# A change to a kernel

A Trainium2 kernel in Tile. Each change is traced through the code before it is run; then its result is given, and at the end why.

## The inputs

From the reference program:

~~~python
kernel_name = 'mk_macaron_d4_jaxref_r8_7e680e'
~~~

The reference program's inputs, by name, type and shape:

~~~text
L0_attn_x: float32 [4, 1024, 128]
L0_attn_Wq: float32 [128, 128]
L0_attn_Wk: float32 [128, 128]
L0_attn_Wv: float32 [128, 128]
L0_attn_Wfc: float32 [128, 128]
L0_ffn_router_w: float32 [8, 128]
L0_ffn_w1: float32 [8, 512, 128]
L0_ffn_b1: float32 [8, 512]
L0_ffn_w2: float32 [8, 128, 512]
L0_ffn_b2: float32 [8, 128]
L1_attn_w_qkv: float32 [128, 384]
L1_attn_w_out: float32 [128, 128]
L1_attn_b_out: float32 [128]
L1_ffn_w_gate: int32 [384, 128]
L1_ffn_w_up: int32 [384, 128]
L1_ffn_w_down: int32 [128, 384]
L2_attn_Wq: float32 [128, 128]
L2_attn_bq: float32 [128]
L2_attn_Wk: float32 [128, 128]
L2_attn_bk: float32 [128]
L2_attn_Wv: float32 [128, 128]
L2_attn_bv: float32 [128]
L2_attn_gamma: float32 []
L2_ffn_router_w: float32 [128, 8]
L2_ffn_router_b: float32 [8]
L2_ffn_w1: float32 [8, 128, 512]
L2_ffn_b1: float32 [8, 512]
L2_ffn_w2: float32 [8, 512, 128]
L2_ffn_b2: float32 [8, 128]
L3_attn_time_maa_x: float32 [128]
L3_attn_time_maa_w: float32 [128]
L3_attn_time_maa_k: float32 [128]
L3_attn_time_maa_v: float32 [128]
L3_attn_time_maa_r: float32 [128]
L3_attn_time_maa_g: float32 [128]
L3_attn_time_maa_w1: float32 [128, 160]
L3_attn_time_maa_w2: float32 [5, 32, 128]
L3_attn_time_decay: float32 [128]
L3_attn_time_decay_w1: float32 [128, 64]
L3_attn_time_decay_w2: float32 [64, 128]
L3_attn_time_faaaa: float32 [16, 8]
L3_attn_W_r: float32 [128, 128]
L3_attn_W_k: float32 [128, 128]
L3_attn_W_v: float32 [128, 128]
L3_attn_W_g: float32 [128, 128]
L3_attn_W_o: float32 [128, 128]
L3_attn_ln_gamma: float32 [128]
L3_attn_ln_beta: float32 [128]
L3_ffn_W_r: float32 [128, 128]
L3_ffn_W_k: float32 [128, 128]
L3_ffn_W_v: float32 [128, 128]
L3_ffn_mu_r: float32 [128]
L3_ffn_mu_k: float32 [128]
~~~

## The kernel

This version passes the check below. Parts that the changes do not touch are left out, as marked.

~~~python
# ... lines 1 to 5 stand in the diff
from concourse import mybir
from concourse._compat import with_exitstack
F32 = mybir.dt.float32
F32R = mybir.dt.float32r
I32 = mybir.dt.int32
BF16 = mybir.dt.bfloat16
AF = mybir.ActivationFunctionType
ALU = mybir.AluOpType
AX = mybir.AxisListType
P = 128
B, S, D = 4, 1024, 128
NH, HD = 16, 8
NE, FC = 8, 4
NT = S // P
HALF = 512
# ... lines 21 to 25 left out
MOE_W = 2 * FC * P + FC + D
HIDC = 3
RING = 4
# ... lines 29 to 34 left out
    for _, a in items:
# ... lines 36 to 41 left out
def _where(items):
    at, out = 0, {}
    for name, a in items:
        shape = np.shape(a)
# ... lines 46 to 54 left out
    c0 = [
        ("ident", np.eye(P, dtype=f)),
        ("mean", np.full((P, P), 1.0 / P, f)),
        ("rev", np.broadcast_to((8 - n8).astype(f), (P, 8))),
        ("below", (p[:, None] < p[None, :]).astype(f)),
        ("ones", np.ones((P, P), f)),
# ... lines 61 to 75 left out
    sin, cos = np.sin(angles).astype(f), np.cos(angles).astype(f)
    sign = np.where(dd < HD // 2, -1.0, 1.0).astype(f)
    c1 = [
        ("cos", cos.T[dd // 2]),
        ("sin", sin.T[dd // 2] * sign[:, None]),
    ]
# ... lines 82 to 84 left out
    h, turned = p // HD, np.arange(2)[None, :, None]
# ... lines 86 to 99 left out
def _packs(i):
    bc = np.broadcast_to
# ... lines 102 to 108 left out
    l0a = [
        ("wqkv", np.concatenate([i["L0_attn_Wq"].T, i["L0_attn_Wk"].T, wv], 1)),
        ("wfc", i["L0_attn_Wfc"].T),
    ]
# ... lines 113 to 118 left out
    turned = [2 * d + 1 if d < HD // 2 else 2 * d - HD for d in range(HD)]
    heads = lambda w, order: w.reshape(P, NH, HD)[..., order].reshape(P, D)
    straight = list(range(HD))
    l1a = [
        ("wq", heads(w[:, :D], straight)),
        ("wqt", heads(w[:, :D], turned)),
        ("wk", heads(w[:, D : 2 * D], straight)),
        ("wkt", heads(w[:, D : 2 * D], turned)),
        ("wv", w[:, 2 * D :]),
# ... lines 128 to 152 left out
    at = np.arange(P)
# ... lines 154 to 167 left out
        ("wo", a["W_o"][turn]),
        ("lng", _col(a["ln_gamma"][turn])),
        ("lnb", _col(a["ln_beta"][turn])),
    ]
    return {
        **_constants(),
# ... lines 174 to 183 stand in the diff
        self.n = 0
    def name(self, s):
# ... lines 186 to 194 stand in the diff
        self.nc.tensor.transpose(out, column.to_broadcast([P, P]), self.c0["ident"])
    def load(self, name, pool=None, tag=None, pieces=1):
        src = self.packs[name]
        n = src.shape[1]
        sb = self.t(pool or self.wpool, [P, n], tag or name, dtype=src.dtype)
        step = n // pieces
        for i in range(pieces):
            c = slice(i * step, n if i == pieces - 1 else (i + 1) * step)
            (self.nc.sync if i % 2 == 0 else self.nc.gpsimd).dma_start(out=sb[:, c], in_=src[:, c])
        parts = {}
        for part, (at, size, shape) in self.where[name].items():
            v = sb[: shape[0], at : at + size]
            if len(shape) == 3:
                v = v.rearrange("p (a b) -> p a b", b=shape[2])
            parts[part] = v
        return parts
    def add_half(self, b, c, o):
        X = self.X[b]
# ... lines 213 to 219 left out
    def scales(self, pool, wp, sq, tag, tiles=NT):
        n = min(P, HALF // tiles)
        var = self.t(pool, [P, tiles, n], "bank")
        for i in range(tiles):
            self.mm(var[:, i, :], sq[:, i * P : (i + 1) * P], self.c0["mean"][:, 0:n])
        var = var[:, :, 0]
        std = self.t(wp, [P, tiles], tag + "std")
        self.nc.scalar.activation(std, var, AF.Sqrt, bias=self.eps_ln)
# ... lines 228 to 230 left out
    def route(self, ps, wp, m, batches, out):
        nc, c0 = self.nc, self.c0
# ... lines 233 to 235 left out
        blocks = blocks_of(gt)
        column = c0["column"][:, 0:blocks]
        one = lambda shape, tag, dtype=F32: self.t(wp, shape, tag, dtype, bufs=1)
        kept = lambda shape, tag, dtype=F32: self.t(wp, shape, tag + mark, dtype, bufs=1)
        bank = lambda shape: self.t(ps, list(shape), "bank")
        rows = self.tc.dram_tile([gt * P, D], F32, name=self.name("rows"))
        L = one([P, gt, NE], "g_l")
        for n, b in enumerate(batches):
            X = self.X[b]
# ... lines 245 to 267 left out
        full = [P, gt, NE]
        small = lambda tag: one([P, gt, 1], tag)
        wide = lambda a: a.to_broadcast(full)
        rev = wide(c0["rev"].unsqueeze(1))
        pick = one([P, 2, gt, NE], "g_pick")
        at = one(full, "g_at")
# ... lines 274 to 289 left out
        flat = taken.rearrange("p e i -> p (e i)")
# ... lines 291 to 293 left out
        tiles = counts[:, 1, :]
        upto = one([P, NE, gt], "g_upto")
        v.tensor_tensor_scan(upto.rearrange("p e i -> p (e i)"), c0["ones"][:, 0 : NE * gt], tiles, 0.0, ALU.mult, ALU.add)
        of = one([P, NE, 1], "g_of")
        v.tensor_reduce(of, tiles.rearrange("p (e i) -> p e i", i=gt), AX.X, ALU.add)
        sq = [P, NE, gt]
        cmp = one(sq, "g_cmp")
        v.tensor_tensor(cmp, of.to_broadcast(sq), c0["full"][:, 0:gt].unsqueeze(1).to_broadcast(sq), ALU.is_gt)
        nb = one([P, NE, 1], "g_nb")
        v.tensor_reduce(nb, cmp, AX.X, ALU.add)
        ends = one([P, NE, 1], "g_ends")
# ... lines 305 to 314 left out
        slot = one([P, 2 * gt, 1], "g_slot", I32)
# ... lines 316 to 320 left out
        lane, col = one([P, 2 * gt, 1], "g_lane"), one([P, 2 * gt, 1], "g_col")
# ... lines 322 to 325 left out
        past = one(sh, "g_past")
# ... lines 327 to 332 left out
        expert = kept([1, blocks, 1], "g_expert", I32)
# ... lines 334 to 338 left out
        v.tensor_scalar(cols[:, :, 0, :], at_col, c0["place"], None, ALU.mult)
        v.tensor_tensor(cols[:, :, 1, :], at_col, c0["tile"][:, 0 : 2 * gt].unsqueeze(2).to_broadcast(sh), ALU.mult)
        yield 3
        held = bank((P, 2, blocks))
        for q in range(2 * gt // 4):
            sh = [P, 4, P]
            lanes = self.t(wp, sh, "g_lanes", BF16)
# ... lines 346 to 356 left out
        source = kept([P, blocks], "g_source", U32)
        v.scalar_tensor_tensor(source, w, 0.0, far, ALU.max, ALU.subtract)
        v.scalar_tensor_tensor(far, w, -0.5, c0[f"spare{len(batches)}"], ALU.is_lt, ALU.mult)
        target = kept([P, blocks], "g_target", U32)
        v.tensor_tensor(target, w, far, ALU.add)
        e = small("g_e")
        v.tensor_tensor(e, m1, m2, ALU.subtract)
        nc.scalar.activation(e, e, AF.Tanh, scale=0.5)
        p1, p2 = (self.t(self.res, [P, gt, 1], tag + mark) for tag in ("g_p1", "g_p2"))
        v.tensor_scalar(p1, e, 0.5, 0.5, ALU.mult, ALU.add)
        v.tensor_scalar(p2, e, -0.5, 0.5, ALU.mult, ALU.add)
# ... lines 368 to 374 stand in the diff
        rows, source, target, expert = (plan[k] for k in ("rows", "source", "target", "expert"))
        res = plan["res"] = self.tc.dram_tile([2 * gt * P + blocks * P, D], F32, name=self.name("res"))
        group = self.name("scatter")
        at = lambda ap: bass.IndirectOffsetOnAxis(ap=ap, axis=0)
# ... lines 379 to 390 stand in the diff
            )
            tp = bank((P, P))
            nc.tensor.transpose(tp, xg, self.c0["ident"])
            x = self.t(wp, [P, P], "e_x", bufs=3)
            (nc.scalar.copy if aside else nc.vector.tensor_copy)(x, tp)
            return k, w, x
# ... lines 397 to 403 left out
        def down(k, w, h):
            o = bank((P, D))
            if aside:
                self.mm(o, self.c0["ones"][0:1, :], w[0:1, MOE_W - D :], stop=False)
# ... lines 408 to 410 left out
                    start=fc == 0 and not aside, stop=fc == FC - 1,
                )
            return k, w, o
        def leave(k, w, o):
            y = self.t(wp, [P, D], "e_y", bufs=6)
            if aside:
# ... lines 417 to 427 stand in the diff
                leave(*held[2])
            following = fetch(k) if k < blocks else None
            held = [following, *[step(*x) if x else None for step, x in zip((up, down), held)]]
            yield 2.6 if k < blocks else 1
    def combine(self, ps, wp, batches, b, plan):
        nc = self.nc
        gt = len(batches) * NT
# ... lines 435 to 438 left out
        for c in range(2):
            y.append(self.t(wp, [P, NT, D], f"c_y{c}", bufs=1))
# ... lines 441 to 453 left out
    def l0_attn(self, ps, wp, m, b):
        nc = self.nc
        v = nc.vector
        X = self.X[b]
        scale = 1.0 / math.sqrt(HD)
        bank = lambda shape=(P, HALF): self.t(ps, list(shape), "bank")
        sq = self.t(wp, [P, S], "sq", bufs=1)
        for h in range(2):
            c = slice(h * HALF, (h + 1) * HALF)
            cen = bank()
            self.mm(cen, self.c0["center"], X[:, c])
            nc.scalar.activation(sq[:, c], cen, AF.Square)
        r = self.scales(ps, wp, sq, "a")
        yield 4
# ... lines 468 to 474 stand in the diff
        qkvs = [projected(i) for i in range(QT)]
        def weighed(n):
            sc = self.t(wp, [P, QT, NH, NH], "sc")
            for j in range(QT):
                qkv = qkvs[QT * n + j]
                q = qkv[:, 0, :].rearrange("p (h d) -> p h d", d=HD)
                k = qkv[:, 1, :].rearrange("p (t d) -> p t d", d=HD)
                sh = [P, NH, NH, HD]
                pr = self.t(wp, sh, "prod")
                v.tensor_tensor(pr, q.unsqueeze(2).to_broadcast(sh), k.unsqueeze(1).to_broadcast(sh), ALU.mult)
                v.tensor_reduce(sc[:, j], pr, AX.X, ALU.add)
                if len(qkvs) < NT:
                    qkvs.append(projected(len(qkvs)))
                yield 4.6
            rows = [P, QT * NH, NH]
            flat = sc.rearrange("p a h t -> p (a h) t")
# ... lines 491 to 496 left out
        def summed(n):
# ... lines 498 to 503 left out
            for j in range(QT):
                values = qkvs[QT * n + j][:, 2, :].rearrange("p (d t) -> p d t", d=HD)
# ... lines 506 to 510 left out
            flat = o.rearrange("p a h d -> p (a h) d")
# ... lines 512 to 526 left out
        last = summed(1)
# ... lines 528 to 533 left out
    def l1_weights(self):
        nc = self.nc
        with self.tc.tile_pool(name="l1int", bufs=1) as ip:
            raw = self.load("l1f", ip)
            out = {}
            for k, r in raw.items():
                out[k] = self.t(self.wpool, [P, HIDC, P], f"l1f_{k}")
                flat = r if len(r.shape) == 2 else r.rearrange("p a b -> p (a b)")
# ... lines 542 to 545 left out
    def l1_ffn(self, ps, wp, m, b):
        nc, c0 = self.nc, self.c0
        X = self.X[b]
        bank = lambda shape=(P, HALF): self.t(ps, list(shape), "bank")
        halves = [slice(h * HALF, (h + 1) * HALF) for h in range(2)]
        sq, xc = self.t(wp, [P, S], "sq", bufs=1), self.t(wp, [P, S], "xc", bufs=1)
        for c in halves:
            cen = bank()
# ... lines 554 to 558 left out
        for hf, c in enumerate(halves):
            bc = bank((P, 4, P))
# ... lines 561 to 563 left out
            xn = self.t(wp, [P, HALF], "xn", bufs=1)
            nc.vector.tensor_tensor(xn, xc[:, c], bc.rearrange("p i t -> p (i t)"), ALU.mult)
            h = self.t(wp, [P, HIDC, HALF], "h", bufs=1)
            for i in range(HIDC):
                g = bank()
                self.mm(g, m["wg"][:, i, :], xn)
                s = self.t(wp, [P, HALF], "s")
                nc.scalar.activation(s, g, AF.Silu)
                u = bank()
                self.mm(u, m["wu"][:, i, :], xn)
                nc.vector.tensor_tensor(h[:, i, :], s, u, ALU.mult)
                yield 2
            o = bank()
            for i in range(HIDC):
                self.mm(o, m["wd"][:, i, :], h[:, i, :], start=i == 0, stop=i == HIDC - 1)
            self.add_half(b, c, o)
            yield 3
    def l1_rings(self, pool):
# ... lines 582 to 588 stand in the diff
            fill.memset(z, 0.0)
        fill.memset(self.ring["one"][0].bitcast(F32), 1.0)
# ... lines 591 to 638 stand in the diff
            vp = bank((P, 4, D))
            for i in range(4):
                self.mm(vp[:, i, :], xn[:, i * P : (i + 1) * P], m["wv"])
            nc.scalar.copy(self.ring["vd"][b % 2][:, 4 * hf : 4 * hf + 4, :], vp)
            yield 2
    def l1_spread(self, n):
        b, g4 = n // 4, n % 4
        for i, to in enumerate(("qz", "kz")):
            rows = self.stacks[b][i][4 * g4 : 4 * g4 + 4].rearrange("h a d s -> (h a d) s")
            self.nc.sync.dma_start(out=self.ring[to][n % RING].bitcast(F32), in_=rows)
    def l1_attn(self, m, c1, f):
        nc = self.nc
        scale = HD ** -0.5
        LEAD = 11
        v = nc.vector
# ... lines 654 to 660 stand in the diff
            enter(self.tc.manual_schedule(engines={PE}))
            two = lambda shape=(P, S): self.t(p1, list(shape), "two")
            qz, kz, tops, (ones,) = (self.ring[tag] for tag in ("qz", "kz", "top", "one"))
            va = [self.t(wp, [P, NT, 4, 32], f"va{i}", bufs=1) for i in range(RING)]
            ons = {}
            def values_of(n):
                b, g4 = n // 4, n % 4
                nc.gpsimd.tensor_copy(
                    va[n % RING][:, :, :, 1 : 1 + HD],
                    self.ring["vd"][b % 2][:, :, 32 * g4 : 32 * g4 + 32].rearrange("p t (h d) -> p t h d", d=HD),
                )
            def greatest(unit, pair, nm):
                n, (c, it, h) = unit // 16, (unit // 8, unit % 8 // 2, unit % 2)
                at = (c % 2 * 4 + it) * P
                s = two((P, 2, HALF))
                for j in range(2):
                    rows = slice(64 * pair + 32 * j, 64 * pair + 32 * j + 32)
# ... lines 678 to 693 left out
            def scores(unit, pair, sh, es):
                n, jt, at = unit // 16, unit % 8, unit // 8 % 2 * HALF
                rows = [slice(32 * g, 32 * g + 32) for g in (2 * pair, 2 * pair + 1)]
# ... lines 697 to 704 left out
            def values(unit, o, es, half):
                n, jt = unit // 16, unit % 8
                c = slice(half * HALF // 2, (half + 1) * HALF // 2)
                for g in range(4):
                    self.mm(
                        o[32 * g : 32 * g + 32, c], va[n % RING][:, jt, g, :], es[g][:, c],
                        start=jt == 0 and half == 0, stop=jt == NT - 1 and half == 1,
                    )
            def normalized(chunk, o):
# ... lines 714 to 733 left out
                if g4 == 3:
# ... lines 735 to 747 left out
                    X = self.X[b]
# ... lines 749 to 769 left out
            def feed(b, hf):
# ... lines 771 to 773 left out
                cen, sq, xc = bank(), one("f_sq"), one("f_xc")
# ... lines 775 to 778 left out
                var = bank((P, 4, P))
                for i in range(4):
                    self.mm(var[:, i, :], sq[:, i * P : (i + 1) * P], self.c0["mean"])
                var = var[:, :, 0]
# ... lines 783 to 786 left out
                bc, xn, hs = bank(), one("f_xn"), []
# ... lines 788 to 803 left out
                for i in range(HIDC):
                    self.mm(o, f["wd"][:, i, :], hs[i], start=i == 0, stop=i == HIDC - 1)
                v.scalar_tensor_tensor(X[:, c], o, 0.25, X[:, c], ALU.mult, ALU.add)
                yield
            def chain(*parts):
                for first, part in parts:
                    while at < first:
                        yield
                    for _ in part:
                        yield
                        yield
# ... lines 815 to 821 stand in the diff
            for n in range(RING):
                values_of(n)
            units = B * 4 * 16
            running, nms, shs, pending, o = [chain(*coming)], {}, {}, None, None
            for k in range(units + LEAD + 1):
                at = k
                first = k if k < units else None
                second = k - LEAD if 0 <= k - LEAD < units else None
                if k % 16 == 2 and RING <= k // 16 + 1 < 4 * B:
                    self.l1_spread(k // 16 + 1)
                    values_of(k // 16 + 1)
                if k == 1:
                    running.append(chain(*late))
# ... lines 835 to 859 left out
        one = lambda shape, tag: self.t(wp, shape, tag, bufs=1)
# ... lines 861 to 876 left out
        nc, c0 = self.nc, self.c0
        v = nc.vector
        bank = lambda shape=(P, HALF): self.t(ps, list(shape), "bank")
        one = lambda tag, shape=(P, HALF): self.t(wp, list(shape), tag, bufs=1)
        cen = bank()
        self.mm(cen, c0["center"], X)
        sq, xc, xn, k = (one(tag) for tag in ("sq", "xc", "xn", "k"))
# ... lines 884 to 887 left out
        bc = bank((P, 4, P))
# ... lines 889 to 899 left out
    def l2_attn(self, ps, wp, m, decay, b):
        nc = self.nc
        v = nc.vector
        X = self.X[b]
        gp, G, grow = decay
        bank = lambda shape=(P, HALF): self.t(ps, list(shape), "bank")
# ... lines 906 to 945 left out
        nc, c0 = self.nc, self.c0
        x = self.X[b][:, h * HALF : (h + 1) * HALF]
        cen = self.t(ps, [P, HALF], "bank")
        self.mm(cen, c0["center"], x)
        sq, xc = self.t(tmp, [P, HALF], "n_sq"), self.t(tmp, [P, HALF], "n_xc")
        nc.scalar.activation(sq, cen, AF.Square)
        nc.scalar.copy(xc, cen)
        var = self.t(ps, [P, 4, P], "bank")
        for i in range(4):
            self.mm(var[:, i, :], sq[:, i * P : (i + 1) * P], c0["mean"])
        var = var[:, :, 0]
        std, r = self.t(tmp, [P, 4], "n_std"), self.t(tmp, [P, 4], "n_r")
        nc.scalar.activation(std, var, AF.Sqrt, bias=self.eps_ln)
        nc.vector.reciprocal(r, std)
        bc = self.t(ps, [P, 4, P], "bank")
        for i in range(4):
            self.spread(bc[:, i, :], r[:, i : i + 1])
        xn = self.t(wp, [P, HALF + 1], "xn", bufs=3)
# ... lines 964 to 981 left out
    def l3_ffn(self, ps, tmp, wp, m, b, h, seen):
        nc = self.nc
        bank = lambda: self.t(ps, [P, HALF], "bank")
        one = lambda tag: self.t(wp, [P, HALF], tag, bufs=1)
        X = self.X[b][:, h * HALF : (h + 1) * HALF]
        xn = seen[h] = self.normed(ps, tmp, wp, b, h, seen[h - 1] if h else None)
# ... lines 988 to 1011 left out
    def together(self, matmuls, after=None):
        order = mybir.DependencyInfo(mybir.DependencyClass.NoSync, mybir.DependencyReason.DATA)
        for out, lhsT, rhs, start, stop in reversed(matmuls):
            i = self.nc.tensor.matmul(out, lhsT, rhs, start=start, stop=stop).ins
            if after is not None:
                self.tc.add_manual_dep(i, after.name, order, reason="side by side")
# ... lines 1018 to 1022 left out
        bank = lambda shape=(P, HALF): self.t(ps, list(shape), "bank")
        one = lambda tag, rows=P, bufs=1: self.t(wp, [rows, HALF], tag, bufs=bufs)
        xn = seen[h] = self.normed(ps, tmp, wp, b, h, seen[h - 1] if h else None)
# ... lines 1026 to 1066 left out
        act(wdec, wdec, AF.Exp, scale=-1.0)
# ... lines 1068 to 1085 left out
        held = []
# ... lines 1087 to 1120 left out
    def l3_finish(self, ps, wp, m, c3, b, h, given):
# ... lines 1122 to 1124 left out
        bank = lambda shape=(P, HALF): self.t(ps, list(shape), "bank")
        X = self.X[b][:, h * HALF : (h + 1) * HALF]
        cen = bank()
        self.mm(cen, c3["gcenter"], y)
        sq, yc = self.t(wp, [P, HALF], "t1", bufs=1), self.t(wp, [P, HALF], "t2", bufs=1)
        act(sq, cen, AF.Square)
        nc.scalar.copy(yc, cen)
        var = bank((P, 4, P))
        for i in range(4):
            self.mm(var[:, i, :], sq[:, i * P : (i + 1) * P], c3["gmean"])
        var = var[:, :, 0:NH]
        std, rs = self.t(wp, [P, 4, NH], "gstd"), self.t(wp, [P, 4, NH], "grs")
        act(std, var, AF.Sqrt, bias=self.eps_gn)
        v.reciprocal(rs, std)
        wide = self.t(wp, [P, 4, HD, NH], "t3", bufs=1)
        nc.scalar.copy(wide, rs.unsqueeze(2).to_broadcast([P, 4, HD, NH]))
        yield 5
        bc = bank((P, 4, P))
        for i in range(4):
            nc.tensor.transpose(bc[:, i, :], wide[:, i].rearrange("p j h -> p (j h)"), self.c0["ident"])
        v.tensor_tensor(yc, yc, bc.rearrange("p i t -> p (i t)"), ALU.mult)
        v.tensor_tensor(yc, yc, g, ALU.mult)
        o = bank()
        self.mm(o, m["olnb"], g, stop=False)
        self.mm(o, m["olng"], yc, start=False)
# ... lines 1150 to 1156 stand in the diff
                enter(self.psum(name, n)) for name, n in (("l3wave", 2), ("l3acc", 1), ("l3tail", 2), ("l3prep", 3))
            )
            tmp, *front = (enter(sb(name, side="right")) for name in ("l3tmp", "l3even", "l3odd"))
            rec, *end = (enter(sb(name)) for name in ("l3rec", "l3ends0", "l3ends1"))
            given, carries, seen = {}, {}, {}
            start = lambda f, *a: lambda: f(*a)
            units = [(b + i, h) for b in range(0, B, 2) for h in range(2) for i in range(2)]
            fronts, recs, ends = ([], []), [], ([], [])
            for b, h in units:
                u = f"{b}{h}"
                mine = given[b, h] = {}
                wp, wend = front[b % 2], end[b % 2]
                s = [seen.setdefault((b, i), {}) for i in range(3)]
# ... lines 1170 to 1179 left out
    def lanes(self, *lanes):
        lanes = [list(lane) for lane in lanes]
        clock, active, done = [0.0] * len(lanes), [None] * len(lanes), set()
        while any(lanes) or any(active):
            ready = []
            for n, lane in enumerate(lanes):
                if active[n] is None and lane and done.issuperset(lane[0][1]):
                    name, _, start = lane.pop(0)
                    active[n] = (name, start())
                    clock[n] = max(clock[n], min([clock[o] for o in range(len(lanes)) if o != n and active[o]] or [0]))
                if active[n]:
                    ready.append((clock[n], n))
            _, n = min(ready)
            cost = next(active[n][1], None)
            if cost is None:
                done.add(active[n][0])
                active[n] = None
            else:
                clock[n] += cost
    def macaron(self, name, moe, func, groups, marks, more, late=()):
        weights, (side, main), wp = self.packs[name + "m"], (self.side, self.main), self.fp
        plans = {}
        def plan(n, group):
            return plans.setdefault((n, group), {"mark": marks[n, group]})
        def route(n, group, *after, ps=side):
            return f"route{n}{group[0]}", after, lambda: self.route(ps, wp, moe, group, plan(n, group))
        def experts(n, group):
            names = (f"route{n}{group[0]}",)
            return f"experts{n}{group[0]}", names, lambda: self.experts(main, wp, weights, func, group, plan(n, group))
        def combine(n, group):
            for b in group:
                if (n, b) in late:
                    self.late[b] = plan(n, group)
                    continue
                yield f"combine{n}{b}", (f"experts{n}{group[0]}",), lambda b=b: self.combine(side, wp, group, b, plan(n, group))
# ... lines 1215 to 1246 stand in the diff
        self.macaron("l0", moe, AF.Gelu, groups, marks, more, [(1, B - 1)])
    def layer2(self, moe, m, right, enter, ffn):
        A, Z = (0, 1), (2, 3)
        side, main = self.side, self.main
        decay = self.l2_decay(side, enter(right, "l2d"), m, self.c2)
        early = right.enter_context(ExitStack())
        pf = [enter(early, f"l1f1{i}") for i in range(2)]
        pa = []
        def swap():
            early.close()
            pa.extend(enter(right, f"l2a{i}") for i in range(2))
            yield 0
        def more(route):
            first = lambda b: (f"first{b}", (), ffn(pf[b % 2], (side, main)[b % 2] if b < 2 else side, b))
            attn = lambda b: (f"middle{b}", (f"combine0{b}", "swap"), lambda: self.l2_attn(side, pa[b % 2], m, decay, b))
            return (
                [first(0), first(2), attn(0), attn(2)],
                [first(1), first(3), ("swap", ("first2",), swap), attn(1), attn(3)],
                [
                    route(0, A, "first0", "first1", ps=main), route(0, Z, "first2", "first3"),
                    route(1, A, "middle0", "middle1", "combine01"), route(1, Z, "middle2", "middle3", "combine03"),
                ],
            )
        marks = {(0, A): "_0", (0, Z): "_1", (1, A): "_0", (1, Z): "_1"}
        self.macaron("l2", moe, AF.Relu, ([A, Z], [A, Z]), marks, more)
    def run(self, stages):
        nc = self.nc
        self.X, self.ring, self.rings, self.late, self.stacks = [], {}, ExitStack(), {}, {}
        self.c0 = self.load("c0")
        for b in range(B):
            X = self.t(self.res, [P, S], f"x{b}")
            nc.sync.dma_start(out=X, in_=self.x[:, b * S : (b + 1) * S])
            self.X.append(X)
        self.eps_ln = self.t(self.res, [P, 1], "eps_ln")
# ... lines 1281 to 1286 stand in the diff
        }
        tags = {"l1a": "attn_w", "l3a": "attn_w", "c1": "attn_c", "c2": "attn_c", "c3": "attn_c"}
        have = {}
        def weights(name):
# ... lines 1291 to 1303 stand in the diff
                    nc.scalar.copy(moe["both"][:, P:], self.centered(moe["rw"], NE))
                    with ExitStack() as right:
                        enter = lambda stack, name, bufs=2, side="right": stack.enter_context(sb(name, bufs, side=side))
                        m = dict(weights(name + "a"))
                        ffn = lambda wp, ps, b: lambda: self.l1_ffn(ps, wp, weights("l1f"), b)
                        if name == "l2":
                            self.c2 = weights("c2")
                        if name == "l0":
                            self.layer0(moe, m, right, enter, ffn, weights("l1a"), weights("c1"))
                        else:
                            self.layer2(moe, m, right, enter, ffn)
            elif name == "l1_attn":
# ... lines 1316 to 1333 left out
        return nc.dram_tensor(name, a.shape, mybir.dt.from_np(a.dtype), kind="ExternalInput").ap()
    x = given("in_x_dram", np.ascontiguousarray(inputs["L0_attn_x"].reshape(B * S, D).T))
    for name, items in _packs(inputs).items():
# ... lines 1337 to 1348 left out
~~~

## The check

Each version is built for the chip and then run in the instruction-level simulator with its race detector on. The run must end, and the outputs must be finite and agree with the reference within bounds. A version can fail by a data race, a semaphore race, a deadlock, NaN or inf, wrong values, a read of memory that it has not written, or a refusal by the build. The simulator fills memory that was never written with NaN and refuses most reads of bytes that still belong to an earlier tile. Tile gives a tile its slot at its first write; tiles of one tag take their slots in the order in which the code first writes them, while other ready work may be reordered; a deadlock over slots is found when the kernel is built.

## Change 1, to the kernel above

~~~diff
--- before.py
+++ after.py
@@ -1,5 +1,6 @@
 import math
-from contextlib import ExitStack
+from collections import deque
+from contextlib import ExitStack, contextmanager
 import numpy as np
 import concourse.bass as bass
 import concourse.tile as tile
@@ -174,10 +175,220 @@
         "l0m": l0m, "l0s": l0s, "l0a": l0a, "l1f": l1f, "l1a": l1a,
         "l2m": l2m, "l2s": l2s, "l2a": l2a, "l3f": l3f, "l3a": l3a,
     }
+TABLES = {
+    AF.Exp: ("exp",), AF.Gelu: ("gelu",), AF.Sqrt: ("sqrt",), AF.Silu: ("silu",), AF.Sigmoid: ("sigmoid",),
+    AF.Tanh: ("gelu", "exp", "silu", "sigmoid"),
+}
+class Note:
+    __slots__ = (
+        "engine", "play", "reads", "writes", "busy", "lag", "bytes", "tables", "also", "before", "after", "left", "weight",
+        "at", "end", "opens", "uses", "group",
+    )
+class Score:
+    ENGINES = {"tensor": "PE", "vector": "DVE", "scalar": "Activation", "gpsimd": "Pool", "sync": "SP"}
+    class Voice:
+        def __init__(self, score, engine):
+            self.score, self.engine = score, engine
+        def __getattr__(self, op):
+            return lambda *a, **k: self.score.note(self.engine, op, a, k)
+    def __init__(self, tc, bufs):
+        self.tc, self.nc, self.bufs = tc, tc.nc, bufs
+        self.notes, self.tiles, self.history, self.loose = [], {}, {}, None
+        for engine in self.ENGINES:
+            setattr(self, engine, self.Voice(self, engine))
+    def tile(self, t, pool, tag, bufs):
+        self.tiles[t.tensor.name] = ((pool.name, tag), bufs or self.bufs[pool.name], t.space == bass.MemoryType.PSUM)
+    @contextmanager
+    def allow_low_precision(self, why):
+        self.loose = why
+        yield
+        self.loose = None
+    @staticmethod
+    def place(a):
+        pattern, size, name = [list(x) for x in a.ap], mybir.dt.size(a.dtype), a.tensor.name
+        if a.space == bass.MemoryType.DRAM:
+            last = a.offset + sum(step * (n - 1) for step, n in pattern)
+            return name, 0, 1, a.offset * size, (last + 1) * size
+        row, col = divmod(a.offset, pattern[0][0]) if pattern[0][0] else (0, a.offset)
+        last = col + sum(step * (n - 1) for step, n in pattern[1:])
+        return name, row, row + pattern[0][1], col * size, (last + 1) * size
+    @staticmethod
+    def width(a):
+        return math.prod(n for _, n in list(a.ap)[1:])
+    def note(self, engine, op, a, k):
+        flat = [*a, *k.values()]
+        flat += [x.ap for x in flat if isinstance(x, bass.IndirectOffsetOnAxis)]
+        aps = [x for x in flat if isinstance(x, bass.AP)]
+        out = k["out"] if "out" in k else a[0]
+        wrote = [out] + [k[x] for x in ("accum_out",) if x in k]
+        loose, call = self.loose, getattr(getattr(self.nc, engine), op)
+        def play():
+            if loose is None:
+                return call(*a, **k)
+            with self.nc.allow_low_precision(loose):
+                return call(*a, **k)
+        n = max(self.width(x) for x in aps if x.space != bass.MemoryType.DRAM)
+        tables = TABLES.get(k.get("func", a[2] if op == "activation" and len(a) > 2 else None), ())
+        moved = 0
+        if "dma" in op:
+            moved = P * max(self.width(x) for x in aps if x is not out or out.space != bass.MemoryType.DRAM) * 4
+            busy, lag = (1.05, 3.2) if engine == "gpsimd" else (0.45, 2.2)
+        elif engine == "tensor":
+            n, lag = self.width(out), 0.24
+            full = mybir.dt.size(aps[-1].dtype) == 4
+            busy = 0.00087 * n if op == "transpose" else max(0.13, 0.00175 * n) if full else max(0.07, 0.0005 * n)
+        elif engine == "vector":
+            busy, lag = (0.2 + 0.0063 * n if op == "reciprocal" else 0.2 + 0.00104 * n), 0.06
+        elif engine == "scalar":
+            busy, lag = 0.3 + 0.2 * ("accum_out" in k) + max(0.0, 0.0009 * (n - 128)) + 0.1 * (op == "activation"), 0.06
+        else:
+            busy, lag = 0.15 + (0.0026 if "tensor_tensor" in op else 0.001) * n, 0.1
+        return self.add(engine, play, [x for x in aps if all(x is not w for w in wrote)], wrote, busy, lag, moved, tables)
+    def add(self, engine, play, reads, writes, busy, lag, moved=0, tables=(), group=None):
+        note = Note()
+        note.engine, note.play, note.busy, note.lag, note.bytes, note.tables = engine, play, busy, lag, moved, tables
+        note.before, note.after, note.opens, note.uses, note.group = {}, [], [], set(), group
+        for aps, kind in ((reads, "r"), (writes, "w")):
+            for a in aps:
+                name, *box = self.place(a)
+                if name in self.tiles:
+                    note.uses.add(name)
+                past = self.history.setdefault(name, [])
+                for other, was, its, its_group in past:
+                    if (kind == "w" or was == "w") and other is not note and not (group and group == its_group):
+                        if box[0] < its[1] and its[0] < box[1] and box[2] < its[3] and its[2] < box[3]:
+                            note.before[id(other)] = other
+                if kind == "w" and not group:
+                    past[:] = [
+                        x for x in past
+                        if x[0] is note or not (box[0] <= x[2][0] and x[2][1] <= box[1] and box[2] <= x[2][2] and x[2][3] <= box[3])
+                    ]
+                past.append((note, kind, box, group))
+        self.notes.append(note)
+        return note
+    def order(self):
+        notes = self.notes
+        for i, x in enumerate(notes):
+            x.at, x.end = i, None
+        users, turns, free = {}, {}, {}
+        for x in notes:
+            for name in x.uses:
+                if name not in users:
+                    kind, bufs, bank = self.tiles[name]
+                    turns.setdefault((kind, bufs, bank), []).append(name)
+                    if bank:
+                        x.opens.append(name)
+                        free.setdefault(kind, [0.0] * bufs)
+                users.setdefault(name, []).append(x)
+        for (_, bufs, bank), names in turns.items():
+            for one, other in () if bank else zip(names, names[bufs:]):
+                for y in users[one]:
+                    for x in users[other]:
+                        if x.at < y.at:
+                            raise RuntimeError(f"{other} begins before {one} ends")
+                        if id(y) not in x.before:
+                            x.before[id(y)] = y
+        for x in notes:
+            x.left = len(x.before)
+            for y in x.before.values():
+                y.after.append(x)
+        for x in reversed(notes):
+            x.weight = x.busy + x.lag + x.bytes * 3e-6 + max((y.weight for y in x.after), default=0.0)
+        queue = {kind: deque(names) for (kind, _, bank), names in turns.items() if bank}
+        left = {name: len(users[name]) for names in queue.values() for name in names}
+        last = dict.fromkeys(left, 0.0)
+        alone = set()
+        def needs(name):
+            if name in alone:
+                return False
+            seen, stack = set(), list(users[name])
+            while stack:
+                x = stack.pop()
+                if id(x) in seen or x.end is not None:
+                    continue
+                seen.add(id(x))
+                if any(o != name for o in x.opens):
+                    return True
+                stack.extend(x.before.values())
+            alone.add(name)
+            return False
+        def room(x):
+            when = 0.0
+            for name in x.opens:
+                kind = self.tiles[name][0]
+                if not free[kind] or queue[kind][0] != name and needs(name):
+                    return None
+                when = max(when, min(free[kind]))
+            return when
+        clock = dict.fromkeys(self.ENGINES, 0.0)
+        ready = {e: [] for e in self.ENGINES}
+        since = {}
+        wire, table, out = 0.0, None, []
+        def arrive(x):
+            since[id(x)] = max((y.end for y in x.before.values()), default=0.0)
+            ready[x.engine].append(x)
+        for x in notes:
+            if not x.left:
+                arrive(x)
+        while len(out) < len(notes):
+            best = None
+            for e, xs in ready.items():
+                found = []
+                for x in xs:
+                    when = room(x)
+                    if when is not None:
+                        found.append((max(since[id(x)], when), x))
+                if not found:
+                    continue
+                start = max(clock[e], min(t for t, _ in found))
+                if best is None or start < best[0]:
+                    best = start, e, found
+            start, e, found = best
+            now = [x for t, x in found if t <= start + 0.02]
+            x = max(now, key=lambda x: x.weight)
+            if e == "scalar" and x.tables and table not in x.tables:
+                same = [y for y in now if not y.tables or table in y.tables]
+                if same:
+                    y = max(same, key=lambda y: y.weight)
+                    x = y if y.weight > x.weight - 12.0 else x
+            ready[e].remove(x)
+            busy = x.busy
+            if x.tables and table not in x.tables:
+                busy, table = busy + 1.3, x.tables[0]
+            clock[e] = start + busy
+            x.end = start + busy + x.lag
+            if x.bytes:
+                wire = max(wire, start + busy) + x.bytes * 3e-6
+                x.end = wire + x.lag
+            for name in x.opens:
+                kind = self.tiles[name][0]
+                free[kind].remove(min(free[kind]))
+                queue[kind].remove(name)
+            for name in x.uses & left.keys():
+                left[name] -= 1
+                last[name] = max(last[name], x.end)
+                if not left[name]:
+                    free[self.tiles[name][0]].append(last[name])
+            out.append(x)
+            for y in x.after:
+                y.left -= 1
+                if not y.left:
+                    arrive(y)
+        return out
+    def play(self, spare):
+        engines, before = {getattr(mybir.EngineType, e) for e in self.ENGINES.values()}, None
+        with self.tc.manual_schedule(engines=engines):
+            for x in self.order():
+                if x.group and before == x.group:
+                    self.nc.gpsimd.memset(spare, 0.0)
+                if x.engine == "gpsimd":
+                    before = x.group
+                x.play()
 class Macaron:
     def __init__(self, ctx, tc, x, out, packs, where):
         self.tc, self.nc = tc, tc.nc
         self.x, self.out, self.packs, self.where = x, out, packs, where
+        self.bufs, self.score = {"res": 1, "weights": 1}, None
         pool = lambda name, bufs, **k: ctx.enter_context(tc.tile_pool(name=name, bufs=bufs, **k))
         self.res = pool("res", 1)
         self.wpool = pool("weights", 1)
@@ -186,9 +397,24 @@
         self.n += 1
         return f"{s}_{self.n}"
     def t(self, pool, shape, tag, dtype=F32, **k):
-        return pool.tile(shape, dtype, tag=tag, name=self.name(tag), **k)
+        tile = pool.tile(shape, dtype, tag=tag, name=self.name(tag), **k)
+        if self.score:
+            self.score.tile(tile, pool, tag, k.get("bufs"))
+        return tile
     def psum(self, name, bufs):
-        return self.tc.tile_pool(name=self.name(name), bufs=bufs, space=bass.MemoryType.PSUM, reuse_waits="tile")
+        name = self.name(name)
+        self.bufs[name] = bufs
+        return self.tc.tile_pool(name=name, bufs=bufs, space=bass.MemoryType.PSUM, reuse_waits="tile")
+    def sb(self, name, bufs=2, **k):
+        self.bufs[name] = bufs
+        return self.tc.tile_pool(name=name, bufs=bufs, reuse_waits="tile", **k)
+    @contextmanager
+    def scored(self):
+        self.score = self.nc = Score(self.tc, self.bufs)
+        yield
+        self.nc = self.tc.nc
+        self.score.play(self.idle)
+        self.score = None
     def mm(self, out, lhsT, rhs, start=True, stop=True):
         self.nc.tensor.matmul(out, lhsT, rhs, start=start, stop=stop)
     def spread(self, out, column):
@@ -368,7 +594,7 @@
         out.update(rows=rows, source=source, target=target, expert=expert, p1=p1, p2=p2)
         yield 2
     def experts(self, ps, wp, weights, func, batches, plan):
-        nc = self.nc
+        nc, real = self.nc, self.tc.nc
         gt = len(batches) * NT
         blocks = blocks_of(gt)
         SP = mybir.EngineType.SP
@@ -379,12 +605,17 @@
         bank = lambda shape: self.t(ps, list(shape), "bank")
         aside = func == AF.Gelu
         def fetch(k):
-            e = nc.values_load(
-                expert[0:1, k, :], engines=[SP], min_val=0, max_val=NE - 1,
-                skip_runtime_bounds_check_because="a count of 8 flags, at most 7",
-            )
             w = self.t(wp, [P, MOE_W], "e_w", bufs=5)
-            nc.sync.dma_start(out=w, in_=weights[:, bass.ds(e * MOE_W, MOE_W)])
+            def load():
+                e = real.values_load(
+                    expert[0:1, k, :], engines=[SP], min_val=0, max_val=NE - 1,
+                    skip_runtime_bounds_check_because="a count of 8 flags, at most 7",
+                )
+                return real.sync.dma_start(out=w, in_=weights[:, bass.ds(e * MOE_W, MOE_W)])
+            if self.score:
+                self.score.add("sync", load, [expert[0:1, k, :]], [w], 0.85, 2.2, P * MOE_W * 4)
+            else:
+                load()
             xg = self.t(wp, [P, D], "e_xg", bufs=6)
             nc.gpsimd.indirect_dma_start(
                 out=xg, out_offset=None, in_=rows[:, :], in_offset=at(source[:, k : k + 1])
@@ -417,11 +648,16 @@
                 nc.scalar.copy(y, o)
             else:
                 nc.vector.tensor_tensor(y, o, w[:, MOE_W - D :], ALU.add)
-            ins = nc.gpsimd.indirect_dma_start(
-                out=res[:, :], out_offset=at(target[:, k : k + 1]), in_=y, in_offset=None
-            )
-            self.tc.declare_no_dep(ins.ins, group=group, reason="the slots of a group have rows of their own")
-            self.tc.add_to_no_dep_group(group, ins.ins)
+            def scatter():
+                ins = real.gpsimd.indirect_dma_start(
+                    out=res[:, :], out_offset=at(target[:, k : k + 1]), in_=y, in_offset=None
+                )
+                self.tc.declare_no_dep(ins.ins, group=group, reason="the slots of a group have rows of their own")
+                self.tc.add_to_no_dep_group(group, ins.ins)
+            if self.score:
+                self.score.add("gpsimd", scatter, [y, target[:, k : k + 1]], [res[:, :]], 1.05, 3.2, P * D * 4, group=group)
+            else:
+                scatter()
         held = [None] * 3
         for k in range(blocks + 3):
             if held[2]:
@@ -468,7 +704,7 @@
         def projected(i):
             pq = bank((P, 3 * D))
             self.mm(pq, X[:, i * P : (i + 1) * P], m["wqkvc"])
-            qkv = self.t(wp, [P, 3, D], "qkv", bufs=9)
+            qkv = self.t(wp, [P, 3, D], "qkv", bufs=8)
             nc.scalar.mul(qkv.rearrange("p a b -> p (a b)"), pq, r[:, i : i + 1])
             return qkv
         QT = 4
@@ -582,7 +818,6 @@
         fill = self.nc.gpsimd
         for tag, n, shape, dtype in (
             ("qz", RING, [P, S], F32R), ("kz", RING, [P, S], F32R), ("top", 2, [P, 4, 4, 32], F32), ("one", 1, [P, P], F32R),
-            ("vd", 2, [P, NT, D], F32),
         ):
             self.ring[tag] = [self.t(pool, shape, f"{tag}{i}", dtype) for i in range(n)]
         for z in self.ring["top"]:
@@ -591,48 +826,43 @@
     def l1_prepare(self, ps, tag, wp, m, c1, b):
         nc, c0 = self.nc, self.c0
         v = nc.vector
-        e = v if b == 0 else nc.gpsimd
         bank = lambda shape=(P, HALF): self.t(ps, list(shape), tag)
-        one = lambda tag, bufs=1, dtype=F32: self.t(wp, [P, HALF], tag, dtype, bufs=bufs)
+        wide = lambda tag: self.t(wp, [P, S], tag, bufs=1)
         halves = [slice(h * HALF, (h + 1) * HALF) for h in range(2)]
-        sqs, xcs = [], []
+        sq, xc = wide("sq"), wide("xc")
         for c in halves:
             cen = bank()
             self.mm(cen, c0["center"], self.X[b][:, c])
-            sq, xc = one("p_sq", 2), one("p_xc", 2)
-            nc.scalar.activation(sq, cen, AF.Square)
-            nc.scalar.copy(xc, cen)
-            sqs.append(sq)
-            xcs.append(xc)
+            nc.scalar.activation(sq[:, c], cen, AF.Square)
+            nc.scalar.copy(xc[:, c], cen)
             yield 2
         var = bank((P, NT, HALF // NT))
         for i in range(NT):
-            self.mm(var[:, i, :], sqs[i // 4][:, i % 4 * P : (i % 4 + 1) * P], c0["mean"][:, 0 : HALF // NT])
+            self.mm(var[:, i, :], sq[:, i * P : (i + 1) * P], c0["mean"][:, 0 : HALF // NT])
         std, r = self.t(wp, [P, NT], "p_std"), self.t(wp, [P, NT], "p_r")
         nc.scalar.activation(std, var[:, :, 0], AF.Sqrt, bias=self.eps_ln)
         v.reciprocal(r, std)
         yield 3
         stacks = self.stacks[b] = [self.tc.dram_tile([NH, 4, HD, S], F32, name=self.name("stack")) for _ in range(2)]
         for hf, c in enumerate(halves):
-            bc, xn = bank(), one("p_xn")
+            bc, xn = bank(), self.t(wp, [P, HALF], "xn", bufs=1)
             for i in range(4):
                 self.spread(bc[:, i * P : (i + 1) * P], r[:, 4 * hf + i : 4 * hf + i + 1])
-            v.tensor_tensor(xn, xcs[hf], bc, ALU.mult)
+            v.tensor_tensor(xn, xc[:, c], bc, ALU.mult)
             yield 2
             for stack, w, order in zip(stacks, "qk", ((0, 1, 0, 1), (0, 1, 1, 0))):
-                t1, t2 = one("rot1"), one("rot2")
-                o = bank()
-                self.mm(o, m["w" + w], xn)
-                v.tensor_tensor(t1, c1["cos"][:, c], o, ALU.mult)
-                yield 2
-                o = bank()
-                self.mm(o, m[f"w{w}t"], xn)
-                v.tensor_tensor(t2, c1["sin"][:, c], o, ALU.mult)
-                whole = one("whole")
-                nc.gpsimd.tensor_tensor(whole, t1, t2, ALU.add)
-                parts = [one(f"half{i}", 1, F32R) for i in range(2)]
-                e.tensor_copy(parts[0], whole)
-                e.tensor_tensor(parts[1], whole, parts[0].bitcast(F32), ALU.subtract)
+                turned = self.t(wp, [P, HIDC, HALF], "h", bufs=1)
+                for i, (of, by) in enumerate(((w, "cos"), (w + "t", "sin"))):
+                    o = bank()
+                    self.mm(o, m["w" + of], xn)
+                    v.tensor_tensor(turned[:, i, :], c1[by][:, c], o, ALU.mult)
+                    if i == 0:
+                        yield 2
+                whole = turned[:, 2, :]
+                nc.gpsimd.tensor_tensor(whole, turned[:, 0, :], turned[:, 1, :], ALU.add)
+                parts = [self.t(wp, [P, HALF], "s", F32R, bufs=2) for _ in range(2)]
+                nc.gpsimd.tensor_copy(parts[0], whole)
+                nc.gpsimd.tensor_tensor(parts[1], whole, parts[0].bitcast(F32), ALU.subtract)
                 for at, i in enumerate(order):
                     nc.sync.dma_start(out=stack[:, at, :, c], in_=parts[i].bitcast(F32))
                 yield 2
@@ -654,7 +884,11 @@
         PE = mybir.EngineType.PE
         with ExitStack() as ctx:
             enter = ctx.enter_context
-            wp = enter(self.tc.tile_pool(name="l1a", bufs=2, reuse_waits="tile"))
+            self.l1_rings(enter(self.sb("l1rings", 1, side="right")))
+            prep = enter(self.sb("l1prep", 1, side="right"))
+            for n in range(RING):
+                self.l1_spread(n)
+            wp = enter(self.sb("l1a"))
             p1 = enter(self.psum("l1m", 2))
             p2 = enter(self.psum("l1s", 3))
             pa = enter(self.psum("l1o", 1))
@@ -815,7 +1049,7 @@
                         yield
             at = -1
             late = [(10, part(b, hf)) for part in (combine, feed) for b in self.late for hf in range(2)]
-            coming = [(64 * b - 61, self.l1_prepare(p2, "s", self.prep, m, c1, b)) for b in range(1, B)]
+            coming = [(64 * b - 61, self.l1_prepare(p2, "s", prep, m, c1, b)) for b in range(1, B)]
             for z in va:
                 nc.gpsimd.memset(z, 0.0)
                 nc.gpsimd.memset(z[:, :, :, 0:1], 1.0)
@@ -1150,7 +1384,7 @@
         v.tensor_tensor(X, X, o, ALU.add)
         yield 6
     def layer3(self, f, t, c3):
-        sb = lambda name, bufs=2, **k: self.tc.tile_pool(name=name, bufs=bufs, reuse_waits="tile", **k)
+        sb = self.sb
         with ExitStack() as ctx:
             enter = ctx.enter_context
             wave, accs, tail, prep = (
@@ -1215,32 +1449,26 @@
         every = [(n, group) for n in range(2) for group in groups[n]]
         blocks = [experts(*g) for g in every]
         back = [task for g in every for task in combine(*g)]
-        self.lanes(blocks, back, *more(route))
+        tasks = more(route)
+        if name == "l0":
+            with self.scored():
+                self.lanes(blocks, back, *tasks)
+        else:
+            self.lanes(blocks, back, *tasks)
     def layer0(self, moe, m, right, enter, ffn, l1a, c1):
         m["wqkvc"] = self.centered(m["wqkv"], 3 * D)
-        early = right.enter_context(ExitStack())
-        pa, pf = enter(early, "l0a"), enter(right, "l1f0", side="left")
-        side, main = self.side, self.main
-        def swap():
-            early.close()
-            self.l1_rings(enter(self.rings, "l1rings", 1))
-            self.prep = enter(self.rings, "l1prep", 1)
-            yield 0
-        def fill():
-            for n in range(RING):
-                self.l1_spread(n)
-            yield 0
+        spare = enter(self.rings, "l1vd", 1)
+        self.ring["vd"] = [self.t(spare, [P, NT, D], f"vd{i}") for i in range(2)]
+        pa, pf = enter(right, "l0a"), enter(right, "l1f0", side="left")
+        side = self.side
         def more(route):
             attn = lambda b, *after: (f"middle{b}", after, lambda: self.l0_attn(side, pa, m, b))
             last = lambda b: (f"last{b}", (f"combine1{b}",), ffn(pf, side, b))
+            prepare = ("prepare", ("last0",), lambda: self.l1_prepare(side, "bank", pf, l1a, c1, 0))
             return (
-                [
-                    route(0, (0,), ps=main), route(0, (1,)), route(0, (2, 3)),
-                    *[attn(b, f"combine0{b}") for b in range(B)], ("swap", (), swap),
-                    ("prepare", ("last0",), lambda: self.l1_prepare(side, "bank", self.prep, l1a, c1, 0)),
-                ],
+                [route(0, (0,)), route(0, (1,)), route(0, (2, 3)), *[attn(b, f"combine0{b}") for b in range(B)]],
                 [route(1, (b,), f"middle{b}") for b in range(B)],
-                [*[last(b) for b in range(B - 1)], ("fill", ("prepare",), fill)],
+                [last(0), prepare, *[last(b) for b in range(1, B - 1)]],
             )
         groups = [(0,), (1,), (2, 3)], [(b,) for b in range(B)]
         marks = {(n, g): f"_{n}{g[0]}" for n in range(2) for g in groups[n]}
@@ -1281,6 +1509,7 @@
         nc.gpsimd.memset(self.eps_ln, LN_EPS)
         self.eps_gn = self.t(self.res, [P, 1], "eps_gn")
         nc.gpsimd.memset(self.eps_gn, GN_EPS)
+        self.idle = self.t(self.res, [P, 1], "idle")
         needs = {
             "l0": ("l0s", "l0a", "l1f"), "l1_attn": ("l1a", "c1"), "l2": ("l2s", "l2a", "c2"),
             "l3": ("l3f", "l3a", "c3"),
@@ -1291,13 +1520,17 @@
             if name not in have:
                 have[name] = self.l1_weights() if name == "l1f" else self.load(name, tag=tags.get(name))
             return have[name]
-        sb = lambda name, bufs=2, **k: self.tc.tile_pool(name=name, bufs=bufs, reuse_waits="tile", **k)
+        sb = self.sb
         for n, name in enumerate(stages):
             for s in stages[n : n + 2]:
                 for w in needs[s]:
                     weights(w)
             if name in ("l0", "l2"):
-                with self.psum("main", 4) as self.main, self.psum("side", 4) as self.side, sb(name + "moe") as self.fp:
+                with ExitStack() as banks, sb(name + "moe") as self.fp:
+                    if name == "l0":
+                        self.main = self.side = banks.enter_context(self.psum("banks", 8))
+                    else:
+                        self.main, self.side = (banks.enter_context(self.psum(n, 4)) for n in ("main", "side"))
                     moe = dict(weights(name + "s"))
                     moe["both"] = self.t(self.res, [P, P + NE], "both", bufs=2)
                     nc.vector.tensor_copy(moe["both"][:, 0:P], self.c0["center"])
~~~

### Trace

1. Hunks in order.
- Imports only.
- `Score`: records notes, derives edges from address boxes, replays under `manual_schedule` on five engines; adds `memset` on `idle`.
- `t`, `psum`, `sb`, `scored`: register tiles and pool `bufs`.
- `experts`: `values_load` plus the `e_w` DMA, and the `res` scatter, become closures.
- `qkv` bufs 9 to 8.
- `vd` leaves `l1_rings`.
- `l1_prepare`: tags `sq`, `xc`, `xn`, `h`, `s`; `parts` always on GpSimd.
- `l1_attn`: opens `l1rings` and `l1prep`, runs `l1_spread(0..3)`.
- `layer3` uses `self.sb`.
- `macaron`, `layer0`: l0 is scored; pool `l1vd`; `swap` and `fill` go; `prepare` follows `last(0)` in pool `l1f0`.
- `run`: tile `idle`; l0 uses one PSUM pool of 8 banks.

2. Recording. Does a call reach `Score` that it cannot serve? `values_load` and `ins.ins` go through `real`. `max(... if x.space != DRAM)` raises on an empty list, but every printed DMA in the scored region has an SBUF side. `self.bufs[pool.name]` holds `res`, `weights`, `l0moe`, `l0a`, `l1f0` and `banks`. The unregistered pool `l1int` opens in the `needs` loop, before `scored`, and `weights("l1f")` then returns from `have`. Parts of `route` and `combine` are left out.

3. Data edges. Can the replay put a read before its writer? `add` links read or write to any earlier write, and write to any earlier read, on overlapping boxes. Keyword operands such as `bias=self.eps_ln` are in `flat`, and `flat += [x.ap ...]` adds `source[:, k:k+1]` for the gather. `load` lists `expert[0:1, k, :]` as read and `w` as written. An in-place operand passed as the same object drops out of the reads and stays as a write, which orders it both ways. Scatters skip edges within their group only; `if kind == "w" and not group` keeps them all in the history, so a read of `res` follows every scatter. No printed dependence is lost.

4. Accumulation under reordering. The Trainium skill, PSUM — Partial Sum Buffer, states that a first matmul clears the written bits of its whole bank on the quadrants it writes. `down` and the `wd` loop write the same `o` box every time, so write-after-write edges keep `start` first. `var[:, i, :]`, `vp[:, i, :]` and the `spread` transposes are complete single writes to disjoint columns; in the order 1, 0, 3, 2 each still overwrites only its own columns. The matmuls into `held` are left out.

5. SBUF turns. Does `begins before ... ends` fire?
- `qkv`, bufs 8: tiles 0..3, then `weighed(0)` appends 4..7 and `len(qkvs) < NT` stops. Tile 8 is batch 1's first; tiles 0 to 7 end inside `middle0`, earlier in the same lane. Batch 3 pairs 24..31 with 16..23 likewise.
- `l1f0`: `last0`, `prepare`, `last1`, `last2` share one lane and are recorded in series. `s` has key bufs 2 from both users. In `prepare`, q parts are tiles n, n+1, and their four DMAs precede the k parts n+2, n+3. `h` for k is first written after q's subtract, the last reader of `whole`.
- `e_w`, bufs 5: trip k runs `leave(k-3)`, then `fetch(k)`; at most three are live.
- Route tags with bufs 1: `route(1, b)` follows `middle b`, which follows all three `route(0, ·)` in their lane.
The added edges form one chain per index modulo bufs, so at most bufs tiles of a tag are live at any point of the emitted order.

6. PSUM accounting. `x.opens` is set only on a tile's first recorded user. `var[:, 1, :]` has no edge to `var[:, 0, :]` and no `opens`, so `room` returns 0.0 for it when `free` is empty. It can be emitted as a ninth live tile; Tile then gives the slot at that write and TensorE, in fixed order, stalls. Is that a cycle? It needs all eight holders to depend on a TensorE instruction behind the stalled one. Holders such as `tp`, `pq`, `cen`, `g` and `u` have a single matmul or transpose and then need only a ScalarE or VectorE read, though the read of `pq` also needs `r`, and so the `var` matmuls. Emission follows start time, so the reads next in those queues mostly rest on earlier matmuls. If `free` holds a future time, all users of that bank are already emitted and the stall ends. A slot deadlock is possible here, on a schedule that cannot be formed by hand, and is not certain.

7. Can `order` itself stall with `best` at None? A tile opens out of turn only when `needs` is false, that is when it finishes without another bank. `pq` needs `r`, which needs `var`, so it is held to its turn until `var` has opened. In-turn opens follow recorded order, where five lanes share eight banks and the printed tasks hold at most one across a `yield`. No stall follows from the printed lines.

8. `l1_prepare` values. i=0 gives `wq` by `cos` into `turned[:, 0, :]`; i=1 gives `wqt` by `sin` into `turned[:, 1, :]`; the sum goes to slice 2, disjoint from both. `sq[:, i*P:(i+1)*P]` for i=4 is columns 512..639, the former `sqs[1][:, 0:128]`; i=7 is 896..1023. `xc[:, c]` equals `xcs[hf]`. GpSimd operands are all SBUF; each VectorE product has one PSUM input. The arithmetic is unchanged.

9. Moved reads. `stacks[0]` is written fully by `prepare` (hf 0 and 1, `at` 0..3) before layer 0 closes; `l1_spread(0..3)` reads heads 0..15 of batch 0 afterwards, outside the score, through tracked DRAM tiles. `vd[0]` is written in both halves in layer 0 and read by `values_of(0..3)`. `prepare(1)` begins at step 3 and writes `vd[1]`; `values_of(4)` runs at k=50, on a timing the diff leaves alone. The removed `swap` carried only pool changes; the `fill` condition on `prepare` is now program order.

10. Pools and space. On the right side `l1vd` opens first, `l0a` above it and closes with `right`; `l1rings` and `l1prep` then open above `l1vd` and close with `ctx`. In `l1_attn` rings plus `vd` stay 44.5 KiB and prep is 4+4+2+6+4 = 20 KiB, as the former 4+4+2+4+2+4. In layer 0, `vd` adds 8 KiB beside `l0a`, `qkv` returns 1.5 KiB, and the 64.5 KiB of rings and prep no longer appear. The rest of `l0a` is left out, so the total cannot be formed. PSUM is 8 of 8 banks.

11. `idle`. The `memset` sits between two same-group scatters on GpSimd, writes a tile nothing reads, and its repeats are tracked writes to one tile. The scatters keep `declare_no_dep` and their own target rows.

12. Weighing. No fault is certain. The possible ones rank: a refusal by the build, for layer-0 space or from left-out calls under `Score` (steps 2, 10); then a slot deadlock from the uncounted ninth PSUM tile (step 6). The riskiest new access is the read of `res` after reordered scatters, closed by `if kind == "w" and not group`. The version is expected to pass.

Verdict before the run: it passes the check (chance of passing: 60 in 100).

### Result

The version deadlocked.

~~~text
DeadlockException: Deadlock detected!
Tile attn_c_2175_8527 (needed by I-8528, InstDMACopy from kernel.py::429) is waiting for a slot of tag 'attn_c' of pool 'weights' (bufs=1); all of that tag's slots are held by attn_c_16_94.
Tile attn_w_5198_19164 (needed by I-19165, InstDMACopy from kernel.py::429) is waiting for a slot of tag 'attn_w' of pool 'weights' (bufs=1); all of that tag's slots are held by attn_w_15_92.
Tile bank_315_415 (needed by I-2299, InstMatmult from kernel.py::227) is waiting for a slot of tag 'bank' of pool 'banks_17' (bufs=8); all of that tag's slots are held by bank_151_251, bank_152_252, bank_153_253, bank_286_386, bank_287_387, bank_288_388, bank_313_413, bank_314_414.
If the tiles on a line above must be live at the same time, raise bufs= for their tag or give some of them another tag.
  line 1578, in kernel: nc, arrays = _build(inputs)
  line 1573, in _build: with tile.TileContext(nc) as tc:
~~~

## Trying a fix

Step 6 found it: `bank_315_415`, wanted by I-2299, is the ninth tile beside the eight held in `banks_17`, whose bufs is 8. Only the first recorded user carries `opens`. The repair puts that user before every other user of its bank; SBUF turns already bind all users.

~~~diff
--- before.py
+++ after.py
@@ -281,4 +281,7 @@
                         free.setdefault(kind, [0.0] * bufs)
                 users.setdefault(name, []).append(x)
+                first = users[name][0]
+                if self.tiles[name][2] and x is not first:
+                    x.before[id(first)] = first
         for (_, bufs, bank), names in turns.items():
             for one, other in () if bank else zip(names, names[bufs:]):
~~~

No PSUM tile can now be touched before its counted opening, and an opening needs a bank whose users were all emitted earlier, so slot waits point backwards. The new edges follow recorded order and cannot close a cycle. `order` could still find no candidate if the recorded order keeps more than 8 banks live, which the printed tasks do not suggest. Left-out reorderings may hide a second fault. Passing is likelier than not. Chance of passing: 80 in 100.

The patched version passed the check.

The run confirms that binding every other user of a bank to its first recorded user removes the slot deadlock; the patched version was not run on a chip. The patch cures the fault and keeps the scored replay and the pool of 8 banks. It gives up a freedom of `order`: no other slice of a bank may be emitted first. The run does not show which instructions closed the cycle.

## Why change 1 failed

The check's rule decides the case: Tile gives a slot at the first write, whichever user makes it. The Trainium skill, PSUM — Partial Sum Buffer, gives eight banks, so the shortage is real. Layer 0 had slice matmuls such as `var[:, i, :]` before the change too, but their order and their slots were left to Tile's own scheduling, without this ledger.

On a chip. The build stops while the instructions are being ordered, so no program exists and nothing reaches a chip.

The trace in hindsight. Step 6 found the hole and then discounted it: "Holders such as `tp`, `pq`, `cen`, `g` and `u` have a single matmul or transpose". It assumed without checking that one extra tile competes with short-lived holders. The printed `room` sets no limit on uncounted tiles, and siblings bypass the out-of-turn test as well as the empty `free`. So step 7's "A tile opens out of turn only when `needs` is false" holds only for the recorded openers.

Step 6's claim that with a future time in `free` "the stall ends" fails once several tiles are unbooked: another of them may already hold the bank that `free` lists. Such tiles, whose opener is a later PE instruction, are likely the holders that close the cycle.

Step 12 ranked this below a refusal for space or under `Score`. The patched version keeps those pools and calls and passes, so that fault is absent. In step 10, the 64.5 KiB includes the 8 KiB of `vd`, which the same step adds back; net of `vd`, 56.5 KiB leave. Step 9's "The removed `swap` carried only pool changes" is too narrow: `swap` also called `l1_rings`, whose `fill.memset` calls now run in `l1_attn`.

To carry over. Where a change reorders instructions under a fixed engine order and keeps its own count of PSUM slots, check that the count is charged at whichever write to a tile is emitted first, or that the write which carries the charge is bound to come first. For tiles written in disjoint slices, count how many can begin without being booked.
